# A change to a kernel

A Trainium2 kernel in Tile. Each change is traced through the code before it is run; then its result is given, and at the end why.

## The inputs

From the reference program:

~~~python
kernel_name = 'mk_adaln_attn_ffn_d2_seqx_r4_903e4a'
~~~

The reference program's inputs, by name, type and shape:

~~~text
x: float32 [8, 512, 256]
cond_1024: float32 [8, 256]
L0_cond_weight: float32 [1, 256, 256, 1]
L0_attn_adj_rows: int32 [32768]
L0_attn_adj_cols: int32 [32768]
L0_attn_adj_vals: float32 [32768]
L0_attn_wq: float32 [256, 64]
L0_attn_wk: float32 [256, 64]
L0_attn_wv_w: float32 [256, 256]
L0_attn_wv_b: float32 [256]
L0_attn_qkv_w: float32 [256, 1536]
L0_attn_out_w: float32 [512, 256]
L0_attn_out_b: float32 [256]
L0_attn_conv_w: float32 [8, 1, 33, 1]
L0_cond2_Wx: float32 [256, 1024]
L0_cond2_Wh: float32 [256, 1024]
L0_cond2_b: float32 [1024]
L0_ffn_Wq: float32 [256, 1024]
L0_ffn_bq: float32 [1024]
L0_ffn_Wk: float32 [256, 1024]
L0_ffn_bk: float32 [1024]
L0_ffn_Wv: float32 [256, 1024]
L0_ffn_bv: float32 [1024]
L0_ffn_Wr: float32 [256, 16]
L0_ffn_br: float32 [16]
L0_ffn_Wo: float32 [256, 256]
L0_ffn_bo: float32 [256]
L1_cond_base_up: float32 [256, 256]
L1_cond_base_down: float32 [256, 256]
L1_cond_ln_gamma: float32 [256]
L1_cond_ln_beta: float32 [256]
L1_cond_W1: float32 [256, 256]
L1_cond_bias1: float32 [256]
L1_cond_W2: float32 [256, 8192]
L1_cond_bias2: float32 [8192]
L1_attn_norm_weight: float32 [256]
L1_attn_w_qkv: float32 [3072, 256]
L1_attn_w_out: float32 [256, 1024]
L1_attn_persist_mem: float32 [16, 4, 64]
L1_cond2_Wx: float32 [256, 256]
L1_cond2_Wh: float32 [256, 256]
L1_cond2_b: float32 [256]
L1_ffn_gate_w: float32 [256, 16]
L1_ffn_gate_b: float32 [16]
L1_ffn_shared_wg: float32 [256, 128]
L1_ffn_shared_wu: float32 [256, 128]
L1_ffn_shared_wd: float32 [128, 256]
L1_ffn_experts_wg: float32 [16, 256, 128]
L1_ffn_experts_wu: float32 [16, 256, 128]
L1_ffn_experts_wd: float32 [16, 128, 256]
~~~

## The kernel

This version passes the check below. Parts that the changes do not touch are left out, as marked.

~~~python
from contextlib import ExitStack
import numpy as np
import concourse.bass as bass
import concourse.tile as tile
from concourse import mybir
from concourse.masks import make_causal_mask, make_identity
F32 = mybir.dt.float32
I32 = mybir.dt.int32
U32 = mybir.dt.uint32
AF = mybir.ActivationFunctionType
ALU = mybir.AluOpType
AX = mybir.AxisListType
PSUM = bass.MemoryType.PSUM
DRAM = bass.MemoryType.DRAM
P = 128
B = 8
S = 512
D = 256
# ... lines 19 to 22 left out
class State:
    def __init__(self, tc, inp, es):
# ... lines 25 to 27 left out
        self.ident = c.tile([P, P], F32, name="ident")
# ... lines 29 to 39 left out
        self.xT = c.tile([P, 2, B, S], F32, name="xT")
        with tc.tile_pool(name="c_ps", bufs=1, space=PSUM) as ps:
            pt = ps.tile([P, 2, B], F32, name="pt")
# ... lines 43 to 49 left out
    def pool(self, es, name, bufs=1, space=None):
        if space is None:
            return es.enter_context(self.tc.tile_pool(name=name, bufs=bufs))
        return es.enter_context(self.tc.tile_pool(name=name, bufs=bufs, space=space))
# ... lines 54 to 59 left out
def nystrom(K, dr, denseT, xgT):
    nc, inp = K.nc, K.inp
    ident, ones = K.ident, K.ones
    mm = nc.tensor.matmul
    H, PR, M = 8, 4, 64
    with ExitStack() as es:
        npool = K.pool(es, "n")
        big = K.pool(es, "n_big", 7)
        sp = K.pool(es, "n_s", 2)
# ... lines 69 to 72 left out
        pp = K.pool(es, "n_po", 2, PSUM)
# ... lines 74 to 106 left out
        for pr in range(PR):
# ... lines 108 to 116 left out
        for pr in range(PR):
# ... lines 118 to 146 left out
        def pairs(lhs, rhs, name):
            po = pv.tile([P, PR, M], F32, name=name, tag="pv")
# ... lines 149 to 153 left out
        X = npool.tile([P, PR, M], F32, name="X")
# ... lines 155 to 162 left out
        for it in range(6):
            py = pairs(XT, Z, "py")
            pyt = pairs(Z, XT, "pyt")
            T = zp.tile([P, PR, M], F32, name="T", tag="T")
            YT = zp.tile([P, PR, M], F32, name="YT", tag="YT")
            nc.vector.scalar_tensor_tensor(T, py, -1.0, eye[:, 0], ALU.mult, ALU.add)
            nc.scalar.copy(YT, pyt)
            for n in (1, 2):
                px = pairs(YT, T, "px")
                T = zp.tile([P, PR, M], F32, name="T", tag="T")
# ... lines 173 to 181 left out
        for pr in range(PR):
# ... lines 183 to 194 left out
        for pr in range(PR):
            p3 = ps.tile([P, S], F32, name="p3", tag="mm")
            for hh in range(2):
                r = slice(hh * 64, hh * 64 + 64)
                mm(p3[r, :], qlT[r, pr, 0:M], kT[r, pr, :], start=True, stop=True)
            nm = sp.tile([P, 1], F32, name="nm")
            sm = sp.tile([P, 1], F32, name="sm")
            e3 = sp.tile([P, S], F32, name="e3")
            nc.vector.tensor_reduce(nm, p3, AX.X, ALU.max, negate=True)
            nc.scalar.activation(e3, p3, AF.Exp, bias=nm, accum_out=sm)
            nc.vector.reciprocal(sm, sm)
            pt3 = pt_.tile([P, 4, P], F32, name="pt3", tag="pt")
            for c in range(4):
                nc.tensor.transpose(pt3[:, c, :], e3[:, c * P : (c + 1) * P], ident)
# ... lines 209 to 215 left out
            nc.vector.tensor_scalar(kv[:, pr, :], pkv, sm, None, ALU.mult)
        a1T = big.tile([P, PR, S], F32, name="a1T", tag="big")
        for c in range(4):
            a1 = sp.tile([P, PR, 2, M], F32, name="a1")
            mx1 = sp.tile([P, 2, PR], F32, name="mx1")
            for hh in range(2):
                r = slice(hh * 64, hh * 64 + 64)
# ... lines 223 to 233 left out
            pt1 = pt_.tile([P, PR, P], F32, name="pt1", tag="pt")
            for pr in range(PR):
                nc.tensor.transpose(pt1[:, pr, :], a1[:, pr].rearrange("p h m -> p (h m)"), ident)
            nc.scalar.copy(a1T[:, :, c * P : (c + 1) * P], pt1)
# ... lines 238 to 240 left out
        oT = big.tile([P, PR, S], F32, name="oT", tag="big")
        for pr in range(PR):
            po = pp.tile([P, S], F32, name="po", tag="po")
            for hh in range(2):
                r = slice(hh * 64, hh * 64 + 64)
                h = 2 * pr + hh
                for j in range(4):
                    lo, hi = max(0, j * P - 16), min(S, j * P + 144)
                    at = lo - (j * P - 16)
                    mm(po[r, lo:hi], v[:, j, h * 64 : h * 64 + 64], toep[:, h, at : at + hi - lo], start=(j == 0), stop=False, skip_group_check=True)
                mm(po[r, :], W2[r, pr, :], a1T[r, pr, :], start=False, stop=True, skip_group_check=True)
            nc.scalar.copy(oT[:, pr, :], po)
        for dc in range(2):
            pg = ps.tile([P, S], F32, name="pg", tag="mm")
            for pr in range(PR):
                mm(pg, outw[:, pr, dc * P : (dc + 1) * P], oT[:, pr, :], start=(pr == 0), stop=(pr == PR - 1))
            nc.vector.tensor_scalar(xgT[:, dc, :], pg, K.cols[:, dc : dc + 1], None, ALU.add)
def modulated(K, denseT):
    nc, inp = K.nc, K.inp
    ident, xT = K.ident, K.xT
    mm = nc.tensor.matmul
    with ExitStack() as es:
        tp = K.pool(es, "a_wt")
        ep = K.pool(es, "a_e", 8)
        sp = K.pool(es, "a_w", 3)
# ... lines 266 to 269 left out
        for b in range(B):
            t = ep.tile([P, 2, 512], F32, name="et", tag="et")
# ... lines 272 to 274 left out
            et.append(t)
# ... lines 276 to 290 left out
        nc.vector.tensor_copy(sel, ident[0:B, 0:B].unsqueeze(2).to_broadcast([B, B, P]))
        for b in range(B):
# ... lines 293 to 297 left out
            for dc in range(2):
                pd = ps.tile([P, 2, D], F32, name="pd", tag="mm")
                for lh in range(2):
                    at = lh * 256 + dc * P
                    for k in range(2):
                        mm(pd[:, lh, :], et[b][:, k, at : at + P], wn[:, k, :], start=(k == 0), stop=(k == 1))
                (nc.scalar.copy if dc else nc.vector.tensor_copy)(denseT[:, dc, b, :].rearrange("p (o lh) -> p lh o", lh=2), pd)
        for b in range(B):
            for dc in range(2):
                pt = ps.tile([P, 2, 2, P], F32, name="pt", tag="mm")
                for k in range(2):
                    for lh in range(2):
                        at = lh * 256 + dc * P
                        nc.tensor.transpose(pt[:, k, lh, :], et[b][:, k, at : at + P], ident)
                nc.scalar.copy(xT[:, dc, b, :].rearrange("p (k i lh) -> p k lh i", k=2, lh=2), pt)
class Edges:
    G = 8
    NE = E // P
    NG = NE // G
    def __init__(self, K, es, dr):
        nc, inp = K.nc, K.inp
        self.K = K
        NE = self.NE
# ... lines 321 to 325 left out
        with K.tc.tile_pool(name="x_i", bufs=1) as ip, K.tc.tile_pool(name="x_ps", bufs=1, space=PSUM) as ps:
# ... lines 327 to 338 left out
    def indices(self, ip, ps):
        K, nc, inp, NE = self.K, self.K.nc, self.K.inp, self.NE
# ... lines 341 to 351 left out
        pt = ps.tile([P, 2, P], F32, name="pct")
        for j in range(2):
            nc.tensor.transpose(pt[:, j, :], cf[:, j * P : (j + 1) * P], K.ident)
        nc.vector.tensor_copy(cn.rearrange("p (j e) -> p j e", j=2), pt)
# ... lines 356 to 361 left out
    def sums(self, enc0, es, alpha):
        K, G, NG = self.K, self.G, self.NG
        nc, mm = K.nc, K.nc.tensor.matmul
# ... lines 365 to 368 left out
        sp = K.pool(es, "x_s", 2)
# ... lines 370 to 377 left out
        nc.scalar.copy(k0, pl)
        U = pu.tile([P, S], F32, name="U")
        oc, ks, kg = {}, {}, {}
        def picks(g):
            oc[g] = []
            for j in range(4):
                t = op.tile([P, G * P], F32, name="oc", tag="oc")
                nc.vector.tensor_scalar(t, self.cb[g], self.pc[:, j : j + 1], None, ALU.is_equal)
                oc[g].append(t)
            self.cb.pop(g)
        picks(0)
        for g in range(NG + 2):
            if g < NG:
                self.load(g + 2)
                p = pk.tile([P, HG * P], F32, name="pk", tag="pk")
                for j, t in enumerate(oc.pop(g)):
# ... lines 394 to 396 left out
                nc.scalar.copy(ks[g], p)
            rows = []
            if g > 1:
                for j in range(HG):
                    for h in range(2):
# ... lines 402 to 404 left out
                        rows.append((j, h, t))
            if g + 1 < NG:
                picks(g + 1)
            if 0 < g <= NG:
                p = pt_.tile([P, HG, P], F32, name="pt", tag="pt")
                t = ks.pop(g - 1)
                for j in range(HG):
                    nc.tensor.transpose(p[:, j, :], t[:, j * P : (j + 1) * P], K.ident)
                kg[g - 1] = sp.tile([P, HG, P], F32, name="kg", tag="kg")
                nc.scalar.copy(kg[g - 1], p)
            for j, h, t in rows:
                mm(U[64 * h : 64 * h + 64, :], kg[g - 2][:, j, 64 * h : 64 * h + 64], t, start=(g == 2 and j == 0), stop=(g == NG + 1 and j == HG - 1))
            kg.pop(g - 2, None)
# ... lines 418 to 425 left out
        pr = pk.tile([P, S], F32, name="pr", tag="pk")
        mm(pr, K.ones, qu, start=True, stop=True)
        nmA = wp.tile([P, 1], F32, name="nmA")
        smA = wp.tile([P, 1], F32, name="smA")
        nc.vector.tensor_reduce(nmA, pr, AX.X, ALU.max, negate=True)
        nc.scalar.activation(alpha, pr, AF.Exp, bias=nmA, accum_out=smA)
        nc.vector.reciprocal(smA, smA)
        nc.vector.tensor_scalar(alpha, alpha, smA, 0.5, ALU.mult, ALU.mult)
def l0_attention(K, es, states):
    nc, tc, inp = K.nc, K.tc, K.inp
    xT = K.xT
    mm = nc.tensor.matmul
# ... lines 438 to 443 left out
    def gating(gp, pp):
        TT, STT = nc.vector.tensor_tensor, nc.vector.scalar_tensor_tensor
        for t in range(0, S, GT):
            ts = slice(t, t + GT)
            d, x = denseT[:, :, :, ts], xT[:, :, :, ts]
            e, v, sg = [gp.tile([P, 2, B, GT], F32, name=n, tag=n) for n in ("e", "v", "sg")]
            pv = pp.tile([P, 2, B * GT], F32, name="pv", tag="pv")
            for dc in range(2):
                for k in range(2):
                    mm(pv[:, dc], wvw[:, k, dc * P : (dc + 1) * P], d[:, k], start=(k == 0), stop=(k == 1))
            for dc in range(2):
                TT(e[:, dc], d[:, dc], xgT[:, dc, ts].unsqueeze(1).to_broadcast([P, B, GT]), ALU.add)
            yield
            for dc in range(2):
                nc.scalar.activation(v[:, dc].rearrange("p b t -> p (b t)"), pv[:, dc], AF.Identity, bias=K.cols[:, 2 + dc : 3 + dc])
                STT(x[:, dc], e[:, dc], 2.0, x[:, dc], ALU.mult, ALU.add)
# ... lines 460 to 470 left out
            for dc in range(2):
                TT(x[:, dc], x[:, dc], v[:, dc], ALU.add)
            yield
    with ExitStack() as e1:
# ... lines 475 to 480 left out
        rest = gating(gp, K.pool(es, "a_pv", 1, PSUM))
        with ExitStack() as e2:
            enc0 = K.pool(e2, "a_wv").tile([P, 2, S], F32, name="enc0")
            nc.vector.tensor_tensor(enc0, denseT[:, :, 0, :], xgT, ALU.add)
            with tc.manual_schedule(engines=ORDERED):
                for g, _ in enumerate(edges.sums(enc0, e2, alpha)):
                    if g == 1:
                        weights = lstm_weights(K, lw)
                    if g in (4, 6):
                        next(rest)
    for _ in range(5):
        next(rest)
    return hT, rest, weights
def lstm_weights(K, wp):
# ... lines 495 to 499 left out
    for t, f, fg in ((wx, 0.5, None), (bias, 0.5, None), (wh, 0.25, 0.5)):
        t5 = t if t is bias else t.rearrange("p k n -> p (k n)")
# ... lines 502 to 504 left out
        if fg is not None:
            nc.vector.tensor_scalar(t5[:, :, 2, :], t5[:, :, 2, :], fg, None, ALU.mult)
    return wx, wh, bias
def lstm(K, hT, rest, weights, extra):
    nc, inp = K.nc, K.inp
    ident, xT = K.ident, K.xT
    mm = nc.tensor.matmul
    STT = nc.vector.scalar_tensor_tensor
    XB = GT
    RB = 8
    with ExitStack() as es:
        wp = K.pool(es, "l_w")
        sp = K.pool(es, "l_s", 3)
# ... lines 518 to 524 left out
        pick = ident.rearrange("p (b t) -> p t b", b=B)
# ... lines 526 to 529 left out
        X = sp.tile([P, 4, 2, B], F32, name="X", tag="X")
        nc.vector.memset(X[:, 3], 0.0)
        def project(t0):
            xw = xp.tile([P, 1024], F32, name="xw", tag="xw")
            px = psx.tile([P, 1024], F32, name="px", tag="px")
            xc = xp.tile([P, 2, P], F32, name="xc", tag="xc")
            for k in range(2):
                nc.gpsimd.tensor_copy(xc[:, k].rearrange("p (b t) -> p b t", b=B), xT[:, k, :, t0 : t0 + XB])
            yield xw
            for n in range(2):
                for k in range(2):
                    mm(px[:, n * 512 : n * 512 + 512], xc[:, k], wx[:, k, n * 512 : n * 512 + 512], start=(k == 0), stop=(k == 1))
                    yield
            for n in range(4):
                c = slice(n * 256, n * 256 + 256)
                nc.vector.tensor_tensor(xw[:, c], px[:, c], bias[:, c], ALU.add)
# ... lines 546 to 548 left out
        def seed(t, xw, part):
            for dst, lo, hi in part:
                for j in range(4):
                    mm(dst[32 * j : 32 * j + B], pick[:, t % XB, :], xw[:, j * 256 + lo : j * 256 + hi], start=True, stop=False)
        proj = project(0)
        xw = next(proj)
        for _ in proj:
            pass
        proj = iter(())
# ... lines 558 to 561 left out
        es.enter_context(K.tc.manual_schedule(engines={E.PE, E.Activation, E.DVE}))
        for t in range(S):
# ... lines 564 to 566 left out
            for dst, lo, hi in parts(t):
                for k in range(2):
                    hp = h0[:, k, :] if t == 0 else (ring[:, t % RB - 1, k] if t % RB else last[:, RB - 1, k])
                    for j in range(4):
                        mm(dst[32 * j : 32 * j + B], hp, wh[:, k, j * 256 + lo : j * 256 + hi], start=False, stop=(k == 1))
# ... lines 572 to 582 left out
            pr = sp.tile([P, 2, 2, B], F32, name="pr", tag="pr")
            STT(pr[:, 1], X[:, 1], 1.0, X[:, 3], ALU.add, ALU.mult)
            STT(pr[:, 0], X[:, 0], 1.0, X[:, 2], ALU.add, ALU.mult)
            X = sp.tile([P, 4, 2, B], F32, name="X", tag="X")
# ... lines 587 to 590 left out
            if t % XB == 7 and t - 7 + XB < S:
                proj = project(t - 7 + XB)
                nxt = next(proj)
            next(proj, None)
            if t % XB < 7:
                next(rest, None)
            if t % XB > 12:
                next(extra, None)
# ... lines 599 to 605 left out
        for _ in extra:
            pass
def in_turn(soft, heads, more):
    soft, heads = iter(soft), iter(heads)
    def give():
        while more:
            if next(more[0], more) is not more:
                return
            more.pop(0)
    next(soft, None)
    give()
    give()
    next(soft, None)
    next(heads, None)
    next(heads, None)
    give()
    next(soft, None)
    next(heads, None)
    give()
    next(heads, None)
    while more:
        give()
def routed_heads(K, hT, T):
    nc, inp = K.nc, K.inp
    ident, ones, xT = K.ident, K.ones, K.xT
    mm = nc.tensor.matmul
    NH, NA = 16, 4
    with ExitStack() as es:
# ... lines 634 to 636 left out
        mp = K.pool(es, "f_m", 9)
        ep = K.pool(es, "f_e", 8)
        sp = K.pool(es, "f_s", 4)
# ... lines 640 to 654 left out
        sm = wp.tile([B, 1], F32, name="sm")
        nc.vector.tensor_reduce(nm, lg, AX.X, ALU.max, negate=True)
        nc.scalar.activation(lg, lg, AF.Exp, bias=nm, accum_out=sm)
        nc.vector.reciprocal(sm, sm)
        nc.vector.tensor_scalar(lg, lg, sm, None, ALU.mult)
# ... lines 660 to 665 left out
        nc.vector.tensor_reduce(sm, gi[:, 0, :], AX.X, ALU.add)
        nc.vector.tensor_scalar(sm, sm, float(NH - NA), None, ALU.add)
        nc.vector.reciprocal(sm, sm)
        nc.vector.tensor_scalar(gi[:, 0, :], gi[:, 0, :], sm, None, ALU.mult)
        nc.vector.tensor_copy(gi[:, 1, :], topi[:, 0:NA])
        gd = wp.tile([B, B, 2, NA], F32, name="gd")
        for b in range(B):
            nc.vector.tensor_scalar(gd[:, b], gi, ident[0:B, b : b + 1], None, ALU.mult)
# ... lines 674 to 678 left out
        for a in range(NA):
            r = slice(32 * a, 32 * a + 32)
# ... lines 681 to 685 left out
        for f in range(2):
            r = slice(64 * f, 64 * f + 64)
# ... lines 688 to 693 left out
        for a in range(4):
            r = slice(32 * a, 32 * a + 32)
# ... lines 696 to 703 left out
        W, Q, V, SM, ET, OT = {}, {}, {}, {}, {}, {}
# ... lines 705 to 718 left out
        def prepare(b):
# ... lines 720 to 727 left out
            bg = gp.tile([P, 4], F32, name="bg", tag="bg", bufs=3)
# ... lines 729 to 731 left out
        def project(b, i):
# ... lines 733 to 735 left out
            for h in range(2):
                pp = pj.tile([P, S], F32, name="pp", tag="pj")
                for k in range(2):
                    mm(pp, wr_[:, k, i, h], hT[:, k, b, :], start=(k == 0), stop=(k == 1))
                if i == 0:
                    nc.scalar.activation(Q[b][:, i, h, :], pp, AF.Identity, bias=bg[:, h : h + 1], scale=gq[:, b : b + 1])
                else:
                    nc.scalar.activation(Q[b][:, i, h, :], pp, AF.Identity, bias=bs[:, h, 1:2])
                yield
        def values(b):
            w = W[b][0]
            v = V[b] = qp.tile([P, 4, NA, 64], F32, name="v", tag="v")
            for cc in range(2):
                pv = pj.tile([P, 2, NA, 64], F32, name="pv", tag="pj")
                for c in range(2):
                    at = (2 * cc + c) * P
                    for k in range(2):
                        mm(pv[:, c], hT[:, k, b, at : at + P], w[:, k, :, 128:192], start=(k == 0), stop=(k == 1))
                nc.vector.tensor_copy(v[:, 2 * cc : 2 * cc + 2], pv)
                yield
        def scores(b, c):
            pe = [psc.tile([P, S], F32, name="pe", tag="pe") for _ in range(NA)]
            for h in range(2):
                for a in range(NA):
                    r = slice(32 * a, 32 * a + 32)
                    mm(pe[a], Q[b][r, 0, h, c * P : (c + 1) * P], Q[b][r, 1, h, :], start=(h == 0), stop=(h == 1))
            nm = sp.tile([P, NA], F32, name="nm", tag="nm")
            su = sp.tile([P, NA], F32, name="su", tag="su")
            rc = sp.tile([P, NA], F32, name="rc", tag="rc")
            sm = SM[b, c] = [mp.tile([P, S], F32, name="sm", tag="sm") for _ in range(NA)]
            for a in range(NA):
                nc.vector.tensor_reduce(nm[:, a : a + 1], pe[a], AX.X, ALU.max, negate=True)
                nc.scalar.activation(sm[a], pe[a], AF.Exp, bias=nm[:, a : a + 1], accum_out=su[:, a : a + 1])
            for a2 in range(2):
                yield
                nc.vector.reciprocal(rc[:, 2 * a2 : 2 * a2 + 2], su[:, 2 * a2 : 2 * a2 + 2])
                for a in (2 * a2, 2 * a2 + 1):
                    nc.vector.tensor_scalar(sm[a], sm[a], rc[:, a : a + 1], None, ALU.mult)
        def transposes(b, c):
            sm = SM.pop((b, c))
            ET[b, c] = []
            for a in range(NA):
                pt = ptr.tile([P, 4, P], F32, name="pt", tag="pt")
                for j in range(4):
                    nc.tensor.transpose(pt[:, j, :], sm[a][:, j * P : (j + 1) * P], ident)
                t = ep.tile([P, 4, P], F32, name="eT", tag="eT")
                (nc.scalar.copy if a % 2 else nc.vector.tensor_copy)(t, pt)
                ET[b, c].append(t)
                yield
        def average(b, c):
            eT, bg = ET.pop((b, c)), W[b][3]
            if c == 0:
                OT[b] = qp.tile([P, 2, S], F32, name="oT", tag="oT")
            po = pj.tile([P, 2, P], F32, name="po", tag="pj")
            for pr in range(2):
                for j in range(4):
                    for f in range(2):
                        a = 2 * pr + f
                        mm(po[64 * f : 64 * f + 64, pr, :], V[b][:, j, a, :], eT[a][:, j, :], start=(j == 0), stop=(j == 3))
                if pr == 0:
                    yield
            for pr in range(2):
                nc.scalar.activation(OT[b][:, pr, c * P : (c + 1) * P], po[:, pr, :], AF.Identity, bias=bg[:, 2 + pr : 3 + pr], scale=gh[:, b, 0, pr : pr + 1])
            yield
        def output(b):
            for dc in range(2):
                px = pj.tile([P, S], F32, name="px", tag="pj")
                for pr in range(2):
                    mm(px, wo[:, pr, dc * P : (dc + 1) * P], OT[b][:, pr, :], start=(pr == 0), stop=(pr == 1))
                nc.vector.scalar_tensor_tensor(xT[:, dc, b, :], px, K.cols[:, 4 + dc : 5 + dc], xT[:, dc, b, :], ALU.add, ALU.add)
                yield
# ... lines 807 to 812 left out
        for pieces in (project(0, 0), project(0, 1), values(0)):
            for _ in pieces:
                pass
        units = [(b, c) for b in range(B) for c in range(4)]
        with K.tc.manual_schedule(engines=ORDERED):
            for n in range(len(units) + 2):
                more = [average(*units[n - 2])] if n > 1 else []
                soft = ()
                if n < len(units):
                    b, c = units[n]
                    soft = scores(b, c)
                    if b + 1 < B:
                        if c == 0:
                            prepare(b + 1)
                        else:
                            more.append(values(b + 1) if c == 3 else project(b + 1, c - 1))
                    if c == 3 and b + 2 < B:
                        gather(b + 2)
                    if n == 9:
                        more.append(constants())
                if n > 1 and units[n - 2][1] == 3:
                    more.append(output(units[n - 2][0]))
                in_turn(soft, transposes(*units[n - 1]) if 0 < n <= len(units) else (), more)
class Layer1:
    def __init__(self, K, es, wd):
# ... lines 838 to 845 left out
        self.pmkd = wp.tile([P, 4, 2, 16], F32, name="pmkd")
        self.pmo = wp.tile([64, D], F32, name="pmo")
        self.mask = wp.tile([P, 4 + S], F32, name="mask")
        for t, n in ((self.cos, "cos"), (self.sin, "sin"), (self.pmk, "pm_k"), (self.pmkd, "pm_kd")):
            nc.sync.dma_start(out=t, in_=inp[n])
        self.wqkv = load_kp(nc, wp, inp["w_qkvT"], "wqkv", 3072)
        self.wout = load_kp(nc, wp, inp["w_outT"], "wout", D, k=8)
    def constants(self, K, pool, bank):
# ... lines 854 to 858 left out
        for pr in range(8):
            nc.tensor.matmul(bank, pmv[:, pr, :], self.wout[:, pr, :], start=(pr == 0), stop=(pr == 7))
        nc.vector.tensor_copy(self.pmo, bank)
def adaptive_hidden(K, hT):
    nc, inp = K.nc, K.inp
    mm = nc.tensor.matmul
    with ExitStack() as es:
# ... lines 866 to 887 left out
        pt = ps.tile([P, 2, B], F32, name="pt", tag="ps")
        for k in range(2):
            nc.tensor.transpose(pt[:, k, :], xm[:, k * P : (k + 1) * P], K.ident[:B, :B])
        nc.vector.tensor_copy(cT, pt)
        for m in range(2):
            ph = ps.tile([P, B], F32, name="ph", tag="ps")
            for k in range(2):
                mm(ph, w1[:, k, m * P : (m + 1) * P], cT[:, k, :], start=(k == 0), stop=(k == 1))
            nc.scalar.activation(hT[:, m, :], ph, AF.Gelu, bias=K.cols[:, 6 + m : 7 + m])
def adaptive_weights(K, wd, hT):
    nc, inp = K.nc, K.inp
    mm = nc.tensor.matmul
    with ExitStack() as es:
        sp = K.pool(es, "d_s", 2)
        ps = K.pool(es, "d_ps", 1, PSUM)
        for n in range(16):
            c = slice(n * S, (n + 1) * S)
            w2 = sp.tile([P, 2, S], F32, name="w2")
            nc.sync.dma_start(out=w2, in_=inp["ada_w2"][:, c].rearrange("(k p) n -> p k n", p=P))
            b2 = sp.tile([B, S], F32, name="b2")
            nc.sync.dma_start(out=b2, in_=inp["ada_b2"][c].partition_broadcast(B))
            pw = ps.tile([B, S], F32, name="pw", tag="ps")
            for k in range(2):
                mm(pw, hT[:, k, :], w2[:, k, :], start=(k == 0), stop=(k == 1))
                yield
            ws = sp.tile([B, S], F32, name="ws")
            nc.vector.tensor_tensor(ws, pw, b2, ALU.add)
            nc.sync.dma_start(out=wd[:, c], in_=ws)
            yield
class Attention:
    def __init__(self, K, T, es):
        self.K, self.T, nc = K, T, K.nc
        yp = self.yp = K.pool(es, "t_y", 1)
        self.eps = yp.tile([P, 1], F32, name="eps")
        nc.vector.memset(self.eps, float(np.finfo(np.float32).eps))
        self.hp = K.pool(es, "t_h", 2)
# ... lines 924 to 932 stand in the diff
        self.psc = K.pool(es, "t_sc", 4, PSUM)
        self.y, self.hn, self.q, self.k, self.v = {}, {}, {}, {}, {}
        self.sm, self.eT, self.oT, self.pme = {}, {}, {}, {}
    def bank(self, shape, name):
        return self.pmm.tile(shape, F32, name=name, tag="mm")
    def adapt(self, b):
        K, T, nc, mm = self.K, self.T, self.K.nc, self.K.nc.tensor.matmul
        ab = self.hp.tile([8, 4, D], F32, name="ab", tag="ab")
        nc.sync.dma_start(out=ab, in_=T.wd[b].rearrange("(s r d) -> r s d", s=4, r=8))
        yield
        Wd = self.yp.tile([P, 2, D], F32, name="Wd")
        Wu = self.yp.tile([P, 2, D], F32, name="Wu")
        for dst, base, lhs, rhs in ((Wd, T.down, 2, 3), (Wu, T.up, 1, 0)):
            pw = self.bank([P, 2, D], "pw")
            for k in range(2):
                mm(pw[:, k, :], ab[:, lhs, k * P : (k + 1) * P], ab[:, rhs, :], start=True, stop=True)
            nc.vector.tensor_tensor(dst, pw, base, ALU.add)
            yield
        mid = self.yp.tile([P, 2, S], F32, name="mid", tag="mid")
        self.mid, self.Wu = mid, Wu
        for m in range(2):
            pm_ = self.bank([P, S], "pm_")
            for k in range(2):
                mm(pm_, Wd[:, k, m * P : (m + 1) * P], K.xT[:, k, b, :], start=(k == 0), stop=(k == 1))
            nc.scalar.activation(mid[:, m, :], pm_, AF.Gelu)
            yield
    def residual(self, b):
        K, nc, mm = self.K, self.K.nc, self.K.nc.tensor.matmul
        y = self.yp.tile([P, 2, S], F32, name="y")
        for m in range(2):
            py = self.bank([P, S], "py")
            for k in range(2):
                mm(py, self.Wu[:, k, m * P : (m + 1) * P], self.mid[:, k, :], start=(k == 0), stop=(k == 1))
            nc.vector.tensor_tensor(y[:, m, :], py, K.xT[:, m, b, :], ALU.add)
            yield
        self.y = y
    def norm(self, b):
        K, nc, mm, y = self.K, self.K.nc, self.K.nc.tensor.matmul, self.y
# ... lines 971 to 973 left out
        pn = self.bank([P, S], "pn")
# ... lines 975 to 983 left out
    def rotated(self, b, g, i):
        K, T, nc, mm = self.K, self.T, self.K.nc, self.K.nc.tensor.matmul
        off = 4 * i
        t = self.qp.tile([P, 2, off + S], F32, name="kt" if i else "qt", tag="kt" if i else "qt")
        (self.k if i else self.q)[b, g] = t
        if i:
            nc.gpsimd.tensor_copy(t[:, :, 0:4], T.pmk[:, g])
        A, R = [], []
        for h in range(2):
            pp = self.bank([P, S], "pp")
            for k in range(2):
                mm(pp, T.wqkv[:, k, 0 : 2048].rearrange("p (i g h n) -> p i g h n", i=2, g=4, h=2)[:, i, g, h], self.hn[b][:, k, :], start=(k == 0), stop=(k == 1))
            a = self.rp.tile([P, S], F32, name="ra", tag="ra")
            r = self.rp.tile([P, S], F32, name="rr", tag="rr")
            nc.vector.tensor_tensor(a, pp, T.cos, ALU.mult)
            nc.vector.tensor_tensor(r, pp, T.sin, ALU.mult)
            A.append(a)
            R.append(r)
            if h:
                nc.gpsimd.tensor_tensor(t[:, 0, off : off + S], A[0], R[1], ALU.subtract)
                nc.gpsimd.tensor_tensor(t[:, 1, off : off + S], A[1], R[0], ALU.add)
            yield
    def values(self, b, g):
        T, nc, mm = self.T, self.K.nc, self.K.nc.tensor.matmul
        v = self.v[b, g] = self.vp.tile([P, 4, D], F32, name="v", tag="v")
        for cc in range(2):
            pv = self.bank([P, 2, D], "pv")
            for i in range(2):
                at = (2 * cc + i) * P
                for k in range(2):
                    mm(pv[:, i, :], self.hn[b][:, k, at : at + P], T.wqkv[:, k, 2048 + g * D : 2048 + (g + 1) * D], start=(k == 0), stop=(k == 1))
            nc.scalar.copy(v[:, 2 * cc : 2 * cc + 2, :], pv)
            yield
    def scores(self, b, g, c):
        T, nc, mm = self.T, self.K.nc, self.K.nc.tensor.matmul
        q, k = self.q[b, g], self.k[b, g]
        n = (c + 1) * P
        w = 4 + n
# ... lines 1022 to 1070 stand in the diff
        eT, v = self.eT.pop((b, g, c)), self.v[b, g]
        if c == 0:
            self.oT[b, g] = self.op.tile([P, 2, S], F32, name="oT", tag="oT")
        po = self.bank([P, 2, P], "po")
        for pr in range(2):
            for j in range(c + 1):
# ... lines 1077 to 1102 stand in the diff
        for _ in pieces:
            pass
    with ExitStack() as es:
        A = Attention(K, T, es)
# ... lines 1107 to 1133 stand in the diff
BLOCKS = (6, 8, 11, 7)
def chunk_x(K, M, n, tag):
    xc = M.hp.tile([P, 2, P], F32, name=tag, tag=tag)
    for k in range(2):
        K.nc.gpsimd.tensor_copy(xc[:, k].rearrange("p (b t) -> p b t", b=B), K.xT[:, k, :, n * XB : (n + 1) * XB])
    return xc
def rnn_project(K, M):
    ahead = chunk_x(K, M, 1, "xp")
    for n in range(1, S // XB):
        xc = ahead
        if n + 1 < S // XB:
            ahead = chunk_x(K, M, n + 1, "xp")
        px = (M.psx, M.pxt)[n % 2].tile([P, D], F32, name="px", tag=("px", "xt")[n % 2])
        for k in range(2):
            K.nc.tensor.matmul(px, xc[:, k], M.wx[:, k, :], start=(k == 0), stop=(k == 1))
            if k == 1:
                M.later(lambda n=n, px=px: K.nc.vector.tensor_tensor(M.xw[:, n, :], px, M.rbias, ALU.add))
            yield 1
def rnn_seed(K, M, t):
    pick = K.ident.rearrange("p (b t) -> p t b", b=B)
    for j in range(4):
        K.nc.tensor.matmul(
            M.pg[t % 2][32 * j : 32 * j + B], pick[:, t % XB, :], M.xw[:, t // XB, 64 * j : 64 * j + 64], start=True, stop=False
        )
def rnn_step(K, M, t):
    nc, mm = K.nc, K.nc.tensor.matmul
    at = t % XB
    if at == 0:
        M.last, M.ring = M.ring, M.rg.tile([P, XB, 2, 32], F32, name="ring", tag="ring")
    pg = M.pg[t % 2]
    for k in range(2):
        hp = K.h0T[:, k, :] if t == 0 else (M.ring[:, at - 1, k, 0:B] if at else M.last[:, XB - 1, k, 0:B])
# ... lines 1166 to 1171 left out
    M.pace = nc.vector.transpose(M.ring[:, at].rearrange("p k b -> p (k b)"), h)
class Experts:
    NE = 16
    def __init__(self, K, M, nb):
        self.K, self.M, self.nb = K, M, nb
        self.C, self.first = BLOCKS[nb], sum(BLOCKS[:nb])
        self.NT = (2 * P * self.C + self.NE * (P - 1)) // P
        self.xs, self.ys = M.xs[nb % 2], M.ys[nb % 2][0 : self.NT * P]
# ... lines 1180 to 1184 left out
    def paced(self, dma):
        info = mybir.DependencyInfo(mybir.DependencyClass.Sync, mybir.DependencyReason.SCHED_ONLY)
        self.K.tc.add_manual_dep(dma.ins, self.M.pace.ins.name, info, reason="one at a time")
    def chunk(self, c, ring):
        K, M, NE = self.K, self.M, self.NE
        nc, mm, later = K.nc, K.nc.tensor.matmul, M.later
        t0 = (self.first + c) * XB
# ... lines 1192 to 1198 left out
        pr = M.pd.tile([P, NE], F32, name="pr", tag="pd")
# ... lines 1200 to 1207 left out
        pt = M.pd.tile([P, 2, P], F32, name="pt", tag="pd")
        for k in range(2):
            nc.tensor.transpose(pt[:, k, :], hk[k], K.ident)
        hr = M.ap.tile([P, D], F32, name="hr", tag="hr", bufs=16)
        self.hr.append(hr)
        def turned():
            nc.scalar.copy(hr, pt.rearrange("p k t -> p (k t)"))
            nc.vector.max(out=self.top[:, c, :], in_=rl)
            nc.vector.max_index(out=self.topi[:, c, :], in_max=self.top[:, c, :], in_values=rl)
        later(turned)
# ... lines 1218 to 1221 left out
        pw.append(M.pgu.tile([P, P], F32, name="pw", tag="gu"))
# ... lines 1223 to 1234 left out
        mm(pd, a, M.wd, start=True, stop=False)
        yield 1
        pj = pd.rearrange("p (j k r) -> p k j r", j=4, k=2)
        for k in range(2):
            mm(pj[:, k], xc[:, k], K.ident, start=False, stop=(k == 1))
        acc = M.ap.tile([P, D], F32, name="acc", tag="acc", bufs=27)
        self.acc.append(acc)
# ... lines 1242 to 1250 left out
    def rank(self):
        K, M, NE, NT, C, rp, top = self.K, self.M, self.NE, self.NT, self.C, self.rp, self.top
        nc, mm = K.nc, K.nc.tensor.matmul
# ... lines 1254 to 1261 left out
        both = rp("both", [C, NE])
        nc.vector.tensor_tensor(both, oh[0], oh[1], ALU.add)
        run, half = rp("run", [C + 1, NE]), rp("half", [C + 1, NE])
# ... lines 1265 to 1267 left out
        src, dst = run, half
# ... lines 1269 to 1276 left out
        pk = M.psx.tile([P, C + 1, NE], F32, name="pk", tag="px")
        mm(pk[:, 0:C, :].rearrange("p c e -> p (c e)"), M.before, both.rearrange("p c e -> p (c e)"), start=True, stop=False)
# ... lines 1279 to 1292 left out
        self.row, rf = rp("row", [C, 2], I32), rp("rf", [C, 2])
# ... lines 1294 to 1300 left out
        le = M.rp.tile([P, 2 * max(BLOCKS) + 15, NE], F32, name="le", tag="le", bufs=1)[:, 0:NT]
# ... lines 1302 to 1316 left out
        group = f"scatter{self.nb}"
# ... lines 1318 to 1330 left out
    def tiles(self):
        K, M, NT = self.K, self.M, self.NT
        nc, mm, later = K.nc, K.nc.tensor.matmul, M.later
        W, X, A, T = {}, {}, {}, {}
        def fetch(m):
# ... lines 1336 to 1338 left out
            X[m] = M.sp.tile([P, D], F32, name="x", tag="x", bufs=6)
            nc.sync.dma_start(out=X[m], in_=self.xs[m * P : (m + 1) * P, :])
        def turn(m, k):
            if k == 0:
                T[m] = M.pxt.tile([P, 2, P], F32, name="pt", tag="xt"), M.sp.tile([P, 2, P], F32, name="xT", tag="xT")
            pt, xT = T[m]
            nc.tensor.transpose(pt[:, k, :], X[m][:, k * P : (k + 1) * P], K.ident)
            later(lambda: nc.scalar.copy(xT[:, k, :], pt[:, k, :]))
            if k == 1:
                T.pop(m)
                X[m] = xT
        def gate(m, g):
# ... lines 1351 to 1353 left out
            if g == 0:
                A[m] = M.sp.tile([P, P], F32, name="ea", tag="ea")
            else:
                X.pop(m)
            a = A[m]
# ... lines 1359 to 1363 left out
        def down(m):
            py = M.pd.tile([P, D], F32, name="py", tag="pd")
            M.last = mm(py, A.pop(m), W.pop(m)[:, 2 * D : 3 * D], start=True, stop=True)
            def keep():
                y = M.sp.tile([P, D], F32, name="y", tag="y")
                nc.scalar.copy(y, py)
# ... lines 1370 to 1389 left out
    def collect(self):
        K, M, nc = self.K, self.M, self.K.nc
        C, Y = self.C, {}
        for c in range(C + 2):
            for i in range(2):
                if c < C:
                    y = Y[c, i] = M.sp.tile([P, D], F32, name="yg", tag="yg", bufs=6)
# ... lines 1397 to 1401 left out
                    for _ in range(2 if M.left else 0):
                        yield 0
                if c > 1:
                    acc = self.acc[c - 2]
                    nc.vector.scalar_tensor_tensor(acc, Y.pop((c - 2, i)), self.tw[:, c - 2, i : i + 1], acc, ALU.mult, ALU.add)
                yield 0
            yield 0
            if c > 1:
                t0 = (self.first + c - 2) * XB
                nc.sync.dma_start(out=M.out[:, t0 : t0 + XB, :], in_=acc)
def rnn_moe(K, out):
    nc, inp = K.nc, K.inp
    with ExitStack() as es:
# ... lines 1415 to 1444 left out
        M.before = wp.tile([P, P], F32, name="before")
        nc.vector.tensor_scalar(M.before, col, M.pcol, None, ALU.is_gt)
# ... lines 1447 to 1449 left out
        M.sp = K.pool(es, "m_s", 4)
# ... lines 1451 to 1464 left out
        px = M.psx.tile([P, D], F32, name="px", tag="px")
        for k in range(2):
            nc.tensor.matmul(px, xc[:, k], M.wx[:, k, :], start=(k == 0), stop=(k == 1))
        nc.vector.tensor_tensor(M.xw[:, 0, :], px, M.rbias, ALU.add)
        due = []
        M.later = due.append
        rnn_seed(K, M, 0)
        E = mybir.EngineType
        def consume():
            now = due[:]
            due.clear()
            for f in now:
                f()
        def advance(queue):
            while queue:
                used = next(queue[0], None)
                if used is not None:
                    return used
                queue.pop(0)
            return 0
        big, ranks, chunks, gathers = [rnn_project(K, M)], [], [], []
        def ranked(x):
            yield from x.rank()
            for _ in range(4):
                yield 0
            big.append(tiled(x))
        def tiled(x):
            yield from x.tiles()
            gathers.append(x.collect())
        def chunk(x, c, ring):
            yield from x.chunk(c, ring)
            if c == x.C - 1:
                ranks.append(ranked(x))
        M.left = True
        nb, at = -1, 0
        with K.tc.manual_schedule(engines={E.PE, E.Activation, E.DVE}):
            for t in range(S):
                if t % XB == 0:
                    if t == XB * sum(BLOCKS[: nb + 1]):
                        nb += 1
                        block, at = Experts(K, M, nb), 0
# ... lines 1506 to 1510 left out
                if t % XB == XB - 1:
                    chunks.append(chunk(block, at, M.ring))
                    at += 1
# ... lines 1514 to 1528 left out
def two_layers_kernel(tc, *args):
    inp, out = dict(zip(NAMES, args)), args[-1]
    with ExitStack() as es:
        K = State(tc, inp, es)
        with tc.tile_pool(name="wd", bufs=1, space=DRAM) as dp, ExitStack() as eh:
            wd = dp.tile([B, 8192], F32, name="wd")
            gT = eh.enter_context(tc.tile_pool(name="gT", bufs=1, side="right")).tile([P, 2, B], F32, name="gT")
            el = eh.enter_context(ExitStack())
            def states():
                hp = eh.enter_context(tc.tile_pool(name="hT", bufs=1, side="right"))
                lw = el.enter_context(tc.tile_pool(name="l_w", bufs=1, side="right"))
                K.hpart = hp.tile([P, S // 8, 2, B], F32, name="hpart")
                return hp.tile([P, 2, B, S], F32, name="hT"), lw
            with ExitStack() as e0:
                adaptive_hidden(K, gT)
                hT, rest, weights = l0_attention(K, e0, states)
                lstm(K, hT, rest, weights, adaptive_weights(K, wd, gT))
            el.close()
            with ExitStack() as e1:
                T = Layer1(K, e1, wd)
# ... lines 1549 to 1558 left out
def lay_out(i):
# ... lines 1560 to 1577 left out
    pmkd = np.zeros((4, 32, 4, 2, 4, 4), np.float32)
    pmvd = np.zeros((2, 64, 8, 8, 2, 4), np.float32)
    for h in range(4):
        pmkd[h, :, :, :, h, :] = pmk.reshape(4, 32, 4, 2, 4)[h]
    for pr in range(8):
# ... lines 1583 to 1587 left out
    return dict(
# ... lines 1589 to 1630 left out
        pm_kd=pmkd.reshape(P, 4, 2, 16),
# ... lines 1632 to 1646 left out
def kernel(**inputs):
# ... lines 1648 to 1652 left out
    for name in NAMES:
        a = np.ascontiguousarray(laid[name])
        arrays[f"in_{name}_dram"] = a
        args.append(nc.dram_tensor(f"in_{name}_dram", a.shape, mybir.dt.from_np(a.dtype), kind="ExternalInput").ap())
    args.append(nc.dram_tensor("out_0_dram", (B, S, D), F32, kind="ExternalOutput").ap())
# ... lines 1658 to 1661 left out
~~~

## The check

Each version is built for the chip and then run in the instruction-level simulator with its race detector on. The run must end, and the outputs must be finite and agree with the reference within bounds. A version can fail by a data race, a semaphore race, a deadlock, NaN or inf, wrong values, a read of memory that it has not written, or a refusal by the build. The simulator fills memory that was never written with NaN and refuses most reads of bytes that still belong to an earlier tile. Tile gives a tile its slot at its first write; tiles of one tag take their slots in the order in which the code first writes them, while other ready work may be reordered; a deadlock over slots is found when the kernel is built.

## Change 1, to the kernel above

~~~diff
--- before.py
+++ after.py
@@ -924,9 +924,9 @@
         self.vp = K.pool(es, "t_v", 3)
         self.qp = K.pool(es, "t_q", 2)
         self.rp = K.pool(es, "t_r", 3)
-        self.mp = K.pool(es, "t_m", 9)
-        self.ep = K.pool(es, "t_e", 8)
-        self.op = K.pool(es, "t_o", 5)
+        self.mp = K.pool(es, "t_m", 7)
+        self.ep = K.pool(es, "t_e", 6)
+        self.op = K.pool(es, "t_o", 7)
         self.sp = K.pool(es, "t_s", 4)
         self.pmm = K.pool(es, "t_pm", 2, PSUM)
         self.ptr = K.pool(es, "t_pt", 2, PSUM)
@@ -1022,49 +1022,58 @@
         at = slice(c * P, n)
         lo = 4 if c == 3 else 0
         pe = [self.psc.tile([P, S], F32, name="pe", tag="pe") for _ in range(4)]
+        pp = self.bank([P, 4, 4], "ppm") if lo else None
         for h in range(2):
             for a in range(4):
                 r = slice(32 * a, 32 * a + 32)
                 mm(pe[a][:, 0 : w - lo], q[r, h, at], k[r, h, lo:w], start=(h == 0), stop=(h == 1))
+        if lo:
+            for a in range(4):
+                r = slice(32 * a, 32 * a + 32)
+                for h in range(2):
+                    mm(pp[:, a, :], q[r, h, at], k[r, h, 0:lo], start=(h == 0), stop=(h == 1))
         sm = [self.mp.tile([P, 4 + S], F32, name="sm", tag="sm") for _ in range(4)]
         nm = self.sp.tile([P, 4], F32, name="nm", tag="nm")
         su = self.sp.tile([P, 4], F32, name="su", tag="su")
         if lo:
-            pp = self.bank([P, 4, 4], "ppm")
-            for h in range(2):
-                mm(pp.rearrange("p a m -> p (a m)"), q[:, h, at], T.pmkd[:, g, h], start=(h == 0), stop=(h == 1))
             first = self.sp.tile([P, 4], F32, name="first", tag="first")
             for a in range(4):
                 nc.vector.tensor_scalar(sm[a][:, 0:4], pp[:, a, :], -1.0 / 8.0, None, ALU.mult)
             nc.vector.tensor_reduce(first, pp, AX.X, ALU.max)
             nc.vector.tensor_scalar(first, first, -1.0 / 8.0, None, ALU.mult)
+        rc = self.sp.tile([P, 4], F32, name="rc", tag="rc")
+        if g == 0:
+            self.pme[b, c] = self.sp.tile([P, 16, 4], F32, name="pme", tag=f"pme{c}", bufs=2)
+        self.sm[b, g, c] = sm
         for a in range(4):
             nc.vector.tensor_tensor_reduce(
                 out=sm[a][:, lo:w], in0=pe[a][:, 0 : w - lo], in1=T.mask[:, S - n + lo : 4 + S], scale=-1.0 / 8.0,
                 scalar=first[:, a : a + 1] if lo else 3.0e38, op0=ALU.add, op1=ALU.min, accum_out=nm[:, a : a + 1],
             )
             nc.scalar.activation(sm[a][:, 0:w], sm[a][:, 0:w], AF.Exp, bias=nm[:, a : a + 1], scale=-1.0, accum_out=su[:, a : a + 1])
-        rc = self.sp.tile([P, 4], F32, name="rc", tag="rc")
-        if g == 0:
-            self.pme[b, c] = self.sp.tile([P, 16, 4], F32, name="pme", tag=f"pme{c}", bufs=2)
-        self.sm[b, g, c] = sm
+            if a == 1:
+                yield
         for a2 in range(2):
-            yield
             nc.vector.reciprocal(rc[:, 2 * a2 : 2 * a2 + 2], su[:, 2 * a2 : 2 * a2 + 2])
             for a in (2 * a2, 2 * a2 + 1):
                 nc.vector.tensor_scalar(sm[a][:, 0:w], sm[a][:, 0:w], rc[:, a : a + 1], None, ALU.mult)
                 nc.gpsimd.tensor_copy(self.pme[b, c][:, 4 * g + a, :], sm[a][:, 0:4])
+            yield
     def transposes(self, b, g, c):
         K, nc = self.K, self.K.nc
         sm = self.sm.pop((b, g, c))
         eT = self.eT[b, g, c] = []
-        for a in range(4):
+        m = (4, 2, 1, 1)[c]
+        for i in range(4 // m):
+            w = m * (c + 1)
             pt = self.ptr.tile([P, 4, P], F32, name="pt", tag="pt")
-            for j in range(c + 1):
-                nc.tensor.transpose(pt[:, j, :], sm[a][:, 4 + j * P : 4 + (j + 1) * P], K.ident)
             t = self.ep.tile([P, 4, P], F32, name="eT", tag="eT")
-            (nc.scalar.copy if a % 2 else nc.vector.tensor_copy)(t[:, 0 : c + 1, :], pt[:, 0 : c + 1, :])
-            eT.append(t)
+            for a in range(m):
+                for j in range(c + 1):
+                    at = a * (c + 1) + j
+                    nc.tensor.transpose(pt[:, at, :], sm[i * m + a][:, 4 + j * P : 4 + (j + 1) * P], K.ident)
+                eT.append(t[:, a * (c + 1) : (a + 1) * (c + 1), :])
+            (nc.vector.tensor_copy if i % 2 == 0 and c else nc.scalar.copy)(t[:, 0:w, :], pt[:, 0:w, :])
             yield
     def average(self, b, g, c):
         nc, mm = self.K.nc, self.K.nc.tensor.matmul
@@ -1077,26 +1086,23 @@
                 for f in range(2):
                     a = 2 * pr + f
                     mm(po[64 * f : 64 * f + 64, pr, :], v[:, j, 64 * a : 64 * a + 64], eT[a][:, j, :], start=(j == 0), stop=(j == c))
-            if pr:
-                nc.scalar.copy(self.oT[b, g][:, :, c * P : (c + 1) * P], po)
-            yield
-    def output(self, b, dc):
+        nc.scalar.copy(self.oT[b, g][:, :, c * P : (c + 1) * P], po)
+    def output(self, b, dc, half):
         K, T, nc, mm = self.K, self.T, self.K.nc, self.K.nc.tensor.matmul
-        if dc == 0:
+        if dc == half == 0:
             pt = self.bank([64, 4, P], "ptm")
             for c in range(4):
                 nc.tensor.transpose(pt[:, c, :], self.pme.pop((b, c)).rearrange("p h m -> p (h m)"), K.ident)
             self.eM = self.yp.tile([64, S], F32, name="eM")
             nc.vector.tensor_copy(self.eM, pt.rearrange("p c q -> p (c q)"))
             yield
-        o = slice(dc * P, dc * P + P)
-        px = self.bank([P, S], "px")
+        o, t = slice(dc * P, dc * P + P), slice(half * 256, half * 256 + 256)
+        px = self.bank([P, 256], "px")
         for g in range(4):
             for pr in range(2):
-                mm(px, T.wout[:, 2 * g + pr, o], self.oT[b, g][:, pr, :], start=(g == 0 and pr == 0), stop=False)
-            yield
-        mm(px, T.pmo[:, o], self.eM, start=False, stop=True)
-        nc.vector.tensor_tensor(K.xT[:, dc, b, :], px, K.xT[:, dc, b, :], ALU.add)
+                mm(px, T.wout[:, 2 * g + pr, o], self.oT[b, g][:, pr, t], start=(g == 0 and pr == 0), stop=False)
+        mm(px, T.pmo[:, o], self.eM[:, t], start=False, stop=True)
+        nc.vector.tensor_tensor(K.xT[:, dc, b, t], px, K.xT[:, dc, b, t], ALU.add)
         yield
 def l1_attention(K, T):
     def all_of(pieces):
@@ -1107,27 +1113,45 @@
         for pieces in (A.adapt(0), A.residual(0), A.norm(0), A.rotated(0, 0, 1), A.rotated(0, 0, 0), A.values(0, 0)):
             all_of(pieces)
         units = [(b, g, c) for b in range(B) for g in range(4) for c in range(4)]
+        def step(now, before):
+            first, rest = [], []
+            if now:
+                b, g, c = now
+                nb, ng = (b, g + 1) if g < 3 else (b + 1, 0)
+                ahead = (A.adapt, A.residual, A.norm)[g](b + 1) if g < 3 and b + 1 < B else None
+                out = lambda i: A.output(b - 1, i // 2, i % 2)
+                if c == 0:
+                    first += [ahead] if ahead else []
+                    rest += [out(1)] if b and g == 1 else []
+                elif nb < B:
+                    rest.append((A.rotated(nb, ng, 1), A.rotated(nb, ng, 0), A.values(nb, ng))[c - 1])
+                if b and c == 3 and g < 3:
+                    first.append(out((0, 2, 3)[g]))
+                if c == 3 and not first and rest:
+                    first.append(rest.pop())
+            pieces = (p for x in (first, rest) for g in x for p in g)
+            soft = iter(A.scores(*now)) if now else iter(())
+            turned = A.transposes(*before) if before else iter(())
+            for _ in range(2):
+                next(turned, None)
+            if now and (first and (before is None or before[2] > 1)):
+                next(pieces, None)
+            for _ in turned:
+                pass
+            next(soft, None)
+            if before:
+                A.average(*before)
+            next(soft, None)
+            next(pieces, None)
+            next(soft, None)
+            for _ in pieces:
+                pass
         with K.tc.manual_schedule(engines=ORDERED):
-            for n in range(len(units) + 2):
-                more = []
-                if n > 1:
-                    more.append(A.average(*units[n - 2]))
-                soft = ()
-                if n < len(units):
-                    b, g, c = units[n]
-                    soft = A.scores(b, g, c)
-                    nb, ng = (b, g + 1) if g < 3 else (b + 1, 0)
-                    if c == 0 and g < 3 and b + 1 < B:
-                        more.append((A.adapt, A.residual, A.norm)[g](b + 1))
-                    if c and nb < B:
-                        more.append((A.rotated(nb, ng, 1), A.rotated(nb, ng, 0), A.values(nb, ng))[c - 1])
-                    if b and (g, c) == (0, 3):
-                        more.append(A.output(b - 1, 0))
-                    if b and (g, c) == (1, 0):
-                        more.append(A.output(b - 1, 1))
-                in_turn(soft, A.transposes(*units[n - 1]) if 0 < n <= len(units) else (), more)
+            for n in range(len(units) + 1):
+                step(units[n] if n < len(units) else None, units[n - 1] if n else None)
         for dc in range(2):
-            all_of(A.output(B - 1, dc))
+            for half in range(2):
+                all_of(A.output(B - 1, dc, half))
 class Scope:
     pass
 XB = 16
~~~

### Trace

1. The hunks, in order.
- Pools: `t_m` (tag `sm`) goes from 9 to 7 slots, `t_e` (tag `eT`) from 8 to 6, and `t_o` (tag `oT`) from 5 to 7.
- `scores`: `pp` (tag `mm`, pool `pmm`, 2 PSUM slots) is declared earlier. For c=3 it is now written by eight 32-row matmuls from `q[r, h, at]` and `k[r, h, 0:lo]`. Before, two full-height matmuls against `T.pmkd` wrote it. `rc`, `pme` and the yields move.
- `transposes`: m = (4,2,1,1)[c] heads share one `pt` and one `eT` tile, and the copy engine changes.
- `average`: no longer a generator, with one copy of `po` after both `pr`.
- `output`: split into halves of 256 columns, and `px` is [P,256].
- `l1_attention`: `step` replaces `in_turn`, and `average` runs one unit behind instead of two.

2. The new `pp` matmuls. With c=3, lo=4 and `at`=384:512.
- `mm(pp[:, a, :], q[r, h, at], k[r, h, 0:lo], start=(h == 0), stop=(h == 1))` has K=32, M=128, N=4.
- `r` starts at partition 0, 32, 64, 96 for a=0..3.
- Are `k[:, :, 0:4]` written first? `rotated` does `tensor_copy(t[:, :, 0:4], T.pmk[:, g])` for i=1, so they are.
- Operand starts match between `q` and `k`. The sibling `pe[a]` matmuls use the same 32-row slices.

3. Accumulation flags on `pp`. The tile is 16 fp32 columns, 64 bytes per partition, in one bank.
- a=0, h=0 clears the bank's bits and writes columns 0:4. Then h=1 adds.
- a=1, h=0 clears the bits again and writes columns 4:8. Columns 0:4 keep their data, and that group is finished.
- a=3 ends the same way on columns 12:16.
- The loop has `a` outside and `h` inside, so no two groups are open together. The flags give the right sums.

4. Bank use of `pp`. Do the eight writes to this one bank come from one row tile?
- They do not. The Trainium skill, "TensorE: Matmul & The Clock Gate", states that the row tile comes from the start partition of `lhsT` and `rhs`, and that matmuls on distinct row groups run concurrently, starting a few ns apart.
- a=0, h=1 runs on row tile 0 and writes columns 0:4 on all 128 partitions. The next PE instruction, a=1, h=0, runs on row tile 32 and writes columns 4:8 of the same bank on the same four quadrants.
- The same pairing recurs at a=1→2 and a=2→3.
- The Trainium skill, "PSUM — Partial Sum Buffer", says that different row tiles may not access one bank at the same time and that software must synchronise them. It reports a collision error at 4 or more fp32 columns per matmul, and N=4 here.
- Does anything separate them? No other instruction lies between the eight matmuls, and the columns are disjoint, so there is no data dependency. Two TensorE instructions get queue order only. In-order start and end does not keep their writes from overlapping.
- The passing code avoided this twice. Each `pe[a]` has its own tile from `psc`, and the old `pp` used `q[:, h, at]` over all 128 rows with the block-diagonal `pmkd`.
- The passing `po[r, :]` in `nystrom` pairs each row slice with different output quadrants. `pp[:, a, :]` spans all quadrants, so that case does not cover it.
- Finding: this is a PSUM bank conflict between row tiles, first reached at unit (0,0,3), n=3.

5. `sm` slots, 7, with 4 per unit.
- In `step`, `turned` is exhausted by `for _ in turned` before the first `next(soft)`.
- So all transposes of the previous unit's `sm` are traced before the new `sm` are written. The `pme` copies of that unit were traced in its own step.
- Three slots are free. The fourth `sm` waits on the release of a previous tile whose readers come earlier in every engine's order. No cycle forms.

6. Yields in `scores`. There is one at a==1 and one after each a2, three in all. `step` calls `next(soft)` three times, and the third ends after a2=1. All the work is traced.

7. `transposes` indices.
- c=0: m=4, one trip, w=4, `at`=0..3, scalar copy.
- c=1: m=2, two trips, w=4, `at`=0,1,2,3.
- c=2: m=1, four trips, w=3.
- c=3: four trips, w=4.
- Every column block copied is written. `eT` gets four views of shape [P, c+1, P] in head order `i*m + a`.
- `average(before)` reads them in the same step, so at most 4 of the 6 `eT` slots are live.

8. `pmm` slots, 2, across a yield. The line `next(pieces, None)` before the softmax advances one piece.
- `output` with (dc,half)=(0,0): `pt` is copied to `eM` before its yield.
- `values`: `pv` is copied before its yield.
- `rotated`: both DVE reads of `pp` come before the yield.
- `adapt` and `residual` also read their banks before yielding. The body of `norm` is left out.
- The `pp` of `scores` is read by the DVE ops traced before the a==1 yield, and `po` is copied inside `average`.
- Each printed bank is released before a third one is asked for.

9. Coverage of `output(b-1)`.
- out(0) runs at (g=0,c=3), out(1) at (1,0), out(2) at (1,3) and out(3) at (2,3). That covers all four (dc,half) pairs, with `eM` written first.
- `oT[b-1,3]` is completed by `average` in step (b,0,0), before out(0).
- `px` has one start, 256 columns, and full-row or partition-0 operands.

10. `oT` slots.
- `oT[b,g]` is first written in step (b,g,1).
- At (b,2,1) the live tiles are four of b-1 and three of b, which makes 7.
- out(3) at (b,2,3) frees the four of b-1 before `oT[b,3]` is written at (b,3,1). The count equals the pool size.

11. `pme`, 2 slots per c. The tile `pme[b-1,c]` is read at (b,0,3), and `pme[b+1,c]` is written much later. `xT[:, :, b+1]` is read by `adapt` while `output` writes batch b-1, which is disjoint.

12. SBUF per partition.
- `sm` is 516×4 = 2064 B, and two fewer slots save 4128 B.
- `eT` is 2048 B, and two fewer slots save 4096 B.
- `oT` is 4096 B, and two more slots add 8192 B.
- The net change is about −32 B, so space does not grow.

13. Weighing. Slot counts, indices, flags and first writes close on the printed lines. One fault stands: step 4, consecutive matmuls from row tiles 0, 32, 64 and 96 into the single bank of `pp` with nothing between them. It occurs at every c=3 unit on any schedule, since PE order is fixed by the trace. The forecast is a PSUM bank conflict reported as a race at unit (0,0,3). A refusal at build is the less likely form.

Verdict before the run: it fails with a data race (chance of passing: 10 in 100).

### Result

The version failed with a data race.

~~~text
PsumBankConflict: PSUM bank conflict (core 0): PE WRITE(ppm_35219) and the earlier PE WRITE(ppm_35219) both use PSUM bank 0, partitions 0-31, and nothing orders them: the earlier instruction is PE instruction #21659 and engine PE is only synchronized with PE instructions through #21639. PSUM collision: two Tensor Engine matmuls from different row tiles (stationary operands at SBUF partitions 0 and 32, tiling mode 32x128) write the same PSUM bank quadrant (partitions 0-127 and 0-127) without ordering. The PE array runs different row tiles of one tiling mode concurrently; on trn2 this is NRT error 1004 (PSUM_COLLISION) at 4 or more fp32 columns per matmul and silently wrong sums at 1-2 columns.
Prior Instruction I-35229 :  PE Matmult out=[dt.float32@ppm_35219_set:[[16, 128], [1, 4]]] in=[dt.float32@kt_34926_set+516:[[1032, 32], [1, 4]], dt.float32@qt_34944_set+896:[[1024, 32], [1, 128]]] start_tensor_calc=False stop_tensor_calc=True tile_size=(32, 128) tile_position=(0, 0) 
Current Instruction I-35230 :  PE Matmult out=[dt.float32@ppm_35219_set+4:[[16, 128], [1, 4]]] in=[dt.float32@kt_34926_set+33024:[[1032, 32], [1, 4]], dt.float32@qt_34944_set+33152:[[1024, 32], [1, 128]]] start_tensor_calc=True stop_tensor_calc=False tile_size=(32, 128) tile_position=(32, 0) 
~~~

## Trying a fix

Step 4 found this fault. I-35229 is `a=0, h=1` at tile_position (0, 0); I-35230 is `a=1, h=0` at (32, 0), four bytes further into bank 0. A repair must put every write of `ppm` on one row tile; `T.pmkd` is still loaded for that.

~~~diff
--- before.py
+++ after.py
@@ -1029,8 +1029,6 @@
                 mm(pe[a][:, 0 : w - lo], q[r, h, at], k[r, h, lo:w], start=(h == 0), stop=(h == 1))
         if lo:
-            for a in range(4):
-                r = slice(32 * a, 32 * a + 32)
-                for h in range(2):
-                    mm(pp[:, a, :], q[r, h, at], k[r, h, 0:lo], start=(h == 0), stop=(h == 1))
+            for h in range(2):
+                mm(pp.rearrange("p a m -> p (a m)"), q[:, h, at], T.pmkd[:, g, h], start=(h == 0), stop=(h == 1))
         sm = [self.mp.tile([P, 4 + S], F32, name="sm", tag="sm") for _ in range(4)]
         nm = self.sp.tile([P, 4], F32, name="nm", tag="nm")
~~~

Two full-height matmuls now form one accumulation group over the 16 columns, so no two row tiles share the bank; the block-diagonal `pmkd` gives the same products as before the change. The early place of `pp`, the new schedule and the pools stay. No tile or byte is added. The remaining risk is a second fault in the new order, such as a bank held by the left-out body of `norm`; steps 5 to 11 found none. Chance of passing: 88 in 100.

The patched version passed the check.

The run confirms that the conflict on `ppm` is gone; the patched version was not run on a chip. The patch cures the fault and gives up the per-head prefix matmuls. Two corrections: "four bytes further" is four fp32 columns, 16 bytes, and "must put every write of `ppm` on one row tile" is too strong, since a PSUM tile per row tile also cures, though `psc`, `pmm` and `ptr` already take all eight banks.

## Why change 1 failed

The deciding rule stands in the message and in the Trainium skill, "PSUM — Partial Sum Buffer": different row tiles of one tiling mode must not write one bank and quadrant at once, disjoint columns or not, and software must keep them apart. Before the change, full-height matmuls wrote `pp`, and each 32-row `pe[a]` had its own `psc` tile. The fault would matter on a chip too: that page reports error 1004 at this width (not run on a chip).

The trace in hindsight. Step 4 decided it and holds. The result settles step 13's doubt: the build accepted the kernel and the simulator raised the conflict.

The patched version keeps the pool sizes, `step`, `transposes` and `output`, and it passed, so the run showed no second fault against steps 5 to 12. It did not test those hunks one by one.

Step 8 rested on the left-out body of `norm`, and said so. Step 4 took `psc` as the source of four separate banks from the printed `K.pool(es, "t_sc", 4, PSUM)`. Step 12 used unpadded tile sizes.

To carry over. When matmuls read partition slices of 32 or 64 rows, as when a full-height matmul is split, check where each slice writes: slices from different row tiles of one tiling mode that share a bank and a 32-partition quadrant can collide even on disjoint columns, unless each has its own PSUM tile or a wait or an explicit drain lies between them.
